# A change to a kernel

A Trainium2 kernel in raw Bass. Each change is traced through the code before it is run; then its result is given, and at the end why.

## The inputs

From the reference program:

~~~python
kernel_name = 'mk_adaln_d2_jaxref_r8_de5c29'
~~~

The reference program's inputs, by name, type and shape:

~~~text
L0_attn_x: float32 [2, 1024, 128]
L0_attn_Wq: float32 [128, 128]
L0_attn_Wk: float32 [128, 128]
L0_attn_Wv: float32 [128, 128]
L0_attn_Wo: float32 [128, 128]
L0_ffn_gamma1: float32 [128]
L0_ffn_Wq: float32 [128, 128]
L0_ffn_bq: float32 [128]
L0_ffn_Wdown: float32 [128, 64]
L0_ffn_bdown: float32 [64]
L0_ffn_Wup: float32 [64, 256]
L0_ffn_bup: float32 [256]
L0_ffn_Wo: float32 [128, 128]
L0_ffn_bo: float32 [128]
L0_ffn_gamma2: float32 [128]
L0_ffn_Wg: float32 [128, 8]
L0_ffn_bg: float32 [8]
L0_ffn_We: float32 [8, 128, 128]
L0_c: float32 [2, 128]
L0_wmod: float32 [128, 768]
L1_attn_Wq: float32 [128, 128]
L1_attn_bq: float32 [128]
L1_attn_Wk: float32 [128, 128]
L1_attn_bk: float32 [128]
L1_attn_Wv: float32 [128, 128]
L1_attn_bv: float32 [128]
L1_attn_Wo: float32 [128, 128]
L1_attn_bo: float32 [128]
L1_attn_Wqs: float32 [3, 8]
L1_attn_bqs: float32 [3]
L1_attn_Wks: float32 [3, 8]
L1_attn_bks: float32 [3]
L1_attn_Wvs: float32 [3, 8]
L1_attn_bvs: float32 [3]
L1_attn_temp: float32 []
L1_ffn_Wg: float32 [4, 128, 4]
L1_ffn_bg: float32 [4, 4]
L1_ffn_W1: float32 [4, 128, 512]
L1_ffn_b1: float32 [4, 512]
L1_ffn_W2: float32 [4, 512, 128]
L1_ffn_b2: float32 [4, 128]
L1_c: float32 [2, 128]
L1_wmod: float32 [128, 768]
~~~

## The kernel

This version passes the check below. Parts that the changes do not touch are left out, as marked.

~~~python
from contextlib import ExitStack
import numpy as np
import concourse.bass as bass
from concourse import mybir
P = 128
B, S, D = 2, 1024, 128
H, HD = 16, 8
TB = S // P
T = B * TB
PAIRS = H // 2
LN0, LNF, LN1, LNG = range(4)
SCALED = [LN0, LN1, LNG]
U = B * PAIRS
RING = 4
L = 64
E0 = 8
E1, F1, R1 = 4, 512, 4
X1 = 16
FC = F1 // P
G = 4
GT = T // G
BIG = 1e30
ALU = mybir.AluOpType
ACT = mybir.ActivationFunctionType
# ... lines 25 to 30 stand in the diff
C_END = 1336
VPAD = 24
# ... lines 33 to 49 left out
def build(nc, io, out):
    ctx = ExitStack()
    with ctx:
        def sb(name, shape, dt=F32):
            return ctx.enter_context(nc.sbuf_tensor(name, shape, dt))
        def sem(name):
            return ctx.enter_context(nc.semaphore(name))
        PS = ctx.enter_context(nc.psum_tensor("PS", [P, 8, 512], F32))
        X = sb("X", [P, T, D])
        HX = sb("HX", [P, T, D])
        XH = sb("XH", [P, T, D])
        hT = sb("hT", [P, T * P])
        CST = sb("CST", [P, C_END])
        IDB = sb("IDB", [P, P], BF16)
        ISB = sb("ISB", [P, 3, 2, P], BF16)
        ONES = sb("ONES", [1, P])
        STAT = sb("STAT", [P, T, 6])
        ST1, ST2, ST3, ST4 = (sb(f"ST{n}", [P, T]) for n in range(1, 5))
        IDF = CST[:, C_ID:C_ID + P]
# ... lines 69 to 88 left out
        HXF = HX[:, :, :].rearrange("p t d -> p (t d)")
        SCB = HXF[:, 0:4 * P].rearrange("p (l b n) -> p l b n", l=2, b=B)
        MODC = sb("MODC", [P, 2, 4, B])
        MODR = sb("MODR", [P, 2, B, 4, D])
        SGN = HXF[:, 4 * P:8 * P].rearrange("p (l b n) -> p l b n", l=2, b=B)
        FW = sb("FW", [P, 3, P])
# ... lines 95 to 107 stand in the diff
        BG1 = sb("BG1", [P, R1, E1])
        W1 = sb("W1", [P, E1, F1])
        W2 = sb("W2", [P, E1, FC, D])
        B1 = sb("B1", [P, E1, FC])
        B2C = sb("B2C", [P, E1])
# ... lines 113 to 118 stand in the diff
        VA = keep.enter_context(nc.sbuf_tensor("VA", [P, VPAD + T * 2 * P + 8], F32))
        ZERO = keep.enter_context(nc.sbuf_tensor("ZERO", [2 * HD, S], BF16))
        VV = VA[:, VPAD:VPAD + T * 2 * P].rearrange("p (t u c) -> p t u c", t=T, u=PAIRS)
        over = ExitStack()
        def att(name, shape, dt=F32):
# ... lines 124 to 132 stand in the diff
        NMA = att("NMA", [P, 2, 2, TB])
        NMB = att("NMB", [P, 2, 2, TB])
        NM = att("NM", [P, 2, 2, TB])
        NMR = att("NMR", [P, 2, TB])
        NMP = att("NMP", [P, 2, 2, 3, TB], BF16)
# ... lines 138 to 143 stand in the diff
        TC = PBF[:, 3 * 512:5 * 512].rearrange("p (r n) -> p r n", r=2)
        TR = PBF[:, 5 * 512:8 * 512].rearrange("p (r n) -> p r n", r=3)
        AS = HXF[:, 0:1024].rearrange("p (r n) -> p r n", r=2)
        PT = HXF[:, 1024:2048].rearrange("p (r n) -> p r n", r=2)
        DCM = HXF.rearrange("p (b c n) -> p b c n", b=B, c=TB)
        over.close()
        over = ExitStack()
# ... lines 151 to 156 left out
        SRC = over.enter_context(nc.sbuf_tensor("SRC", [P, 4, 2 * H], F32))
        SSQ = over.enter_context(nc.sbuf_tensor("SSQ", [P, T], F32))
# ... lines 159 to 178 stand in the diff
        s = {n: sem(n) for n in names}
        for l in range(2):
            for n in """hT_psum hT_copied proj_psum proj_read v_copied a_copied
                tile_ready high_ready rest_ready mid_ready parts_ready mx_full mx_reduced nm_ready nm_step nm_split nm_psum
                nm_copied st_full exp_done pv_done o_copied dc_ready rb_psum norm_done o_psum o_added
                qk_in_0 qk_in_1 qk_in_2 qk_in_3 m_in_0 m_in_1 o_out_0 o_out_1""".split():
                s[f"{n}{l}"] = sem(f"{n}{l}")
# ... lines 186 to 192 stand in the diff
        sched = [schedule(True), schedule(False)]
        def group(g):
            return slice(512 * g, 512 * g + 512)
# ... lines 196 to 296 left out
        def _(sp):
# ... lines 298 to 309 left out
            for l in range(2):
# ... lines 311 to 339 left out
                if l == 0:
                    sp.wait_ge(s["pool_init"], POOL_INIT)
# ... lines 342 to 352 left out
            for x in range(X1):
                sp.wait_ge(s["g_cw"], x + 1)
                for e in range(E1):
# ... lines 356 to 361 stand in the diff
                             CWD[x % 2].rearrange("e n -> (e n)").partition_broadcast(P)).then_inc(s[f"g_cw_in_{x % 2}"], 16)
            for g in range(G):
                sp.wait_ge(s["g_fin"], g + 1)
                sp.dma_start(out.rearrange("b (t p) d -> p (b t) d", p=P)[:, GT * g:GT * g + GT, :], X[:, GT * g:GT * g + GT, :])\
                    .then_inc(s["out_done"], 16)
            sp.wait_ge(s["out_done"], 16 * G)
        @block.tensor
        def _(pe):
            mm = nc.tensor.matmul
            tr = nc.tensor.transpose
# ... lines 372 to 376 left out
            mm(PS[:, 2, 16:16 + HD + 1], CST[0:3, C_R3:C_R3 + P], WS9[:, :], start=True, stop=True).then_inc(s["rep_ready"], 1)
# ... lines 378 to 397 left out
            def transpose_tokens(src, full, copied, after):
                sm, value = after
                for g in range(G):
                    pe.wait_ge(sm, value(g))
                    if g >= 2:
                        pe.wait_ge(copied, g - 1)
                    for t in range(GT):
                        last = tr(PS[:, g % 2, P * t:P * t + P], src(GT * g + t), IDF)
                    last.then_inc(full, 1)
# ... lines 407 to 430 left out
            def attention(l):
# ... lines 432 to 493 left out
                for u in range(U):
                    for g, (half, j, q0) in enumerate(granules):
# ... lines 496 to 500 left out
                        if half == 1:
                            if j:
# ... lines 503 to 515 stand in the diff
                    pe.wait_ge(*{"h": (s["f_h"], g + 1), "o": (s["f_out"], 2 * g + 2), "n": (s["f_x2"], g + 1)}[what])
                    if n:
                        pe.wait_ge(s["f_turned"], n)
                    src = HX if what == "n" else XH
# ... lines 520 to 531 left out
                def qkv(t):
# ... lines 533 to 535 left out
                    bank = 6 + t % 2
# ... lines 537 to 552 left out
                def out_product(g):
                    pe.wait_ge(s["f_turned"], turn_at["o", g] + 1)
                    bank_one("o", g)
                    mm(PS[:, 1, :], ONES[0:1, :], FB[0:1, :].unsqueeze(1).broadcast_to([1, GT, P]), start=True, stop=False)
                    for t in range(GT):
                        at = 512 * g + P * t
                        last = mm(PS[:, 1, P * t:P * t + P], hT[:, at:at + P], FW[:, 2, :], start=False, stop=t == GT - 1)
                    last.then_inc(s["f_o"], 1)
# ... lines 561 to 649 left out
                pe.wait_ge(s["f_mix"], E0 * T)
            for l in range(2):
# ... lines 652 to 654 left out
                project(l)
# ... lines 656 to 678 stand in the diff
                return mm(o, wh, xh, start=False, stop=stop)
            def up(x, e):
                tok = slice(512 * (x % G), 512 * (x % G) + 512)
                for f in range(FC):
# ... lines 683 to 693 stand in the diff
                    at = (FC * e + f) % (2 * FC)
# ... lines 695 to 728 stand in the diff
            finish(G - 1)
        @block.scalar
        def _(act):
            A = nc.scalar.activation
            EPS5, EPS6 = EPS[:, 0:1], EPS[:, 1:2]
            steps = [0]
            def alink(ins):
                steps[0] += 1
                ins.then_inc(s["act_step"], 1)
                act.wait_ge(s["act_step"], steps[0])
            def root(z, g):
                four = slice(GT * g, GT * g + GT)
                act.wait_ge(s["ln_var"], G * z + g + 1)
                A(ST3[:, four], ST2[:, four], ACT.Sqrt, scale=1.0 / D, bias=EPS5).then_inc(s["ln_std"], 1)
            def standardise(z, g):
                act.wait_ge(s["ln_scale"], G * SCALED.index(z) + g + 1)
                for t in range(GT * g, GT * g + GT):
                    last = A(XH[:, t, :], X[:, t, :], ACT.Identity, scale=ST1[:, t:t + 1], bias=ST2[:, t:t + 1])
                last.then_inc(s["ln_xhat"], 1)
# ... lines 748 to 762 left out
                def middle(i):
                    act.wait_ge(s[f"rest_ready{l}"], i + 1)
                    A(part(l, i, 1), temp(l, i, TR), ACT.Copy).then_inc(s[f"mid_ready{l}"], 1)
# ... lines 766 to 819 left out
            def copy_hT(full, copied, scale=None, bias=None):
                for g in range(G):
                    act.wait_ge(full, g + 1)
                    if scale is None:
                        A(hT[:, 512 * g:512 * g + 512], PS[:, g % 2, :], ACT.Copy).then_inc(copied, 1)
                    elif bias is None:
                        A(hT[:, 512 * g:512 * g + 512], PS[:, g % 2, :], ACT.Copy, scale=scale(g)).then_inc(copied, 1)
                    else:
                        A(hT[:, 512 * g:512 * g + 512], PS[:, g % 2, :], ACT.Identity, scale=scale(g), bias=bias(g))\
                            .then_inc(copied, 1)
# ... lines 830 to 934 left out
            for l in range(2):
# ... lines 936 to 942 left out
                copy_hT(s[f"hT_psum{l}"], s[f"hT_copied{l}"],
                        scale=lambda g: MODC[:, l, 1, 2 * g // G:2 * g // G + 1], bias=lambda g: MODC[:, l, 0, 2 * g // G:2 * g // G + 1])
                project(l)
# ... lines 946 to 962 stand in the diff
                    act.wait_ge(s["g_up"], k + 1)
                    if k >= FC:
                        act.wait_ge(s["g_lo"], k - FC + 1)
                    A(HMF[:, f, :], PS[:, 2 + f, :], ACT.Gelu_apprx_tanh, bias=B1[:, e, f:f + 1])
                    if f == 0 and E1 * x + e >= 2:
                        act.wait_ge(s["g_y"], E1 * x + e - 1)
                    A(HMH[:, k % (2 * FC), :], PS[:, 2 + f, :], ACT.Gelu_apprx_tanh, bias=B1[:, e, f:f + 1])\
                        .then_inc(s["g_gelu"], 1)
            def tanh(x):
                t = slice(GT * (x % G), GT * (x % G) + GT)
# ... lines 973 to 988 stand in the diff
            step_n = [0]
            def link(ins):
                step_n[0] += 1
                ins.then_inc(s["dve_step"], 1)
                dve.wait_ge(s["dve_step"], step_n[0])
            def batch_row(l, b, k):
                return MODR[:, l, b, k, :].unsqueeze(1).broadcast_to([P, TB, D])
            def statistics(z, g):
                four = slice(GT * g, GT * g + GT)
                for t in range(GT * g, GT * g + GT):
                    last = V.bn_stats(STAT[:, t, :], X[:, t, :])
                link(last)
                V.tensor_tensor(ST1[:, four], STAT[:, four, 1], STAT[:, four, 4], ALU.subtract)
                V.tensor_tensor(ST2[:, four], STAT[:, four, 2], STAT[:, four, 5], ALU.add)
                link(V.tensor_tensor(ST4[:, four], STAT[:, four, 1], STAT[:, four, 4], ALU.add))
                V.tensor_scalar(ST4[:, four], ST4[:, four], 0.5, None, ALU.mult)
                link(V.tensor_tensor(ST1[:, four], ST1[:, four], ST1[:, four], ALU.mult))
                V.scalar_tensor_tensor(ST2[:, four], ST1[:, four], D / 4.0, ST2[:, four], ALU.mult, ALU.add).then_inc(s["ln_var"], 1)
            def scales(z, g):
# ... lines 1008 to 1010 left out
                V.scalar_tensor_tensor(ST2[:, four], ST4[:, four], -1.0, ST1[:, four], ALU.mult, ALU.mult).then_inc(s["ln_scale"], 1)
            def all_statistics(z, g):
                statistics(z, g)
                if g:
                    scales(z, g - 1)
                if g == G - 1:
# ... lines 1017 to 1024 stand in the diff
                def tile(i):
# ... lines 1026 to 1028 left out
                    src = PS[:, 2 + k % 6, :]
                    dve.wait_ge(s[f"proj_psum{l}"], k + 1)
                    if l == 0:
                        tok = slice(512 * (g % 2), 512 * (g % 2) + 512)
                        V.tensor_tensor(dst, src, COS[:, tok], ALU.mult).then_inc(s["proj_read0"], 1)
                        dve.wait_ge(s["proj_psum0"], k + 2)
                        V.tensor_tensor(TC[:, i % 2, :], PS[:, 2 + (k + 1) % 6, :], SIN[:, tok], ALU.mult).then_inc(s["proj_read0"], 1)
                        dve.wait_ge(s["proj_read0"], freed[0][g, x + "r"][1])
                        V.tensor_tensor(dst, dst, TC[:, i % 2, :], ALU.add).then_inc(s["tile_ready0"], 1)
# ... lines 1038 to 1067 left out
            def attention(l):
                granules, chunks = sched[l]
                nch = len(chunks)
                tasks, at = small_tasks[l]
                def reduce(v, n):
                    i, c, a, w = chunks[n]
                    bank = (4, 5, 7)[at["mx", v, n] % 3]
# ... lines 1075 to 1084 left out
                    else:
                        V.tensor_reduce(dst[:, v % 2, a, i:i + 1], PS[:, bank, 0:w], AX.X, ALU.max).then_inc(s[f"mx_reduced{l}"], 1)
                for v in range(U):
                    for n in range(nch):
                        reduce(v, n)
                    dve.wait_ge(s[f"mx_reduced{l}"], (v + 1) * nch)
# ... lines 1091 to 1105 stand in the diff
                    dve.wait_ge(s["ln_std"], G * LNF + g + 1)
                    link(V.reciprocal(ST1[:, four], ST3[:, four]))
# ... lines 1108 to 1111 left out
                    V.tensor_tensor(HX[:, four, :], HX[:, four, :], group_row(b, 1), ALU.add).then_inc(s["f_mod"], 1)
                def group_row(b, k):
                    return MODR[:, 0, b, k, :].unsqueeze(1).broadcast_to([P, GT, D])
                def root_inverse(n):
                    four = slice(GT * (n % G), GT * (n % G) + GT)
                    dve.wait_ge(s["f_rms"], n + 1)
                    V.reciprocal(RRM[:, four], RMS[:, four]).then_inc(s["f_rrms"], 1)
# ... lines 1119 to 1154 left out
                def normalised(p):
                    dve.wait_ge(s["f_acc_c"], p + 1)
                    V.tensor_tensor(XH[:, 2 * p:2 * p + 2, :].rearrange("p t (h d) -> p (t h) d", h=H),
                                    PS[:, 4 + p % 2, 0:256].rearrange("p (x d) -> p x d", d=HD),
                                    to3(SRC[:, p % 4, :], HD), ALU.mult).then_inc(s["f_out"], 1)
# ... lines 1160 to 1315 left out
            for l in range(2):
                if l == 0:
# ... lines 1318 to 1326 left out
                    V.tensor_scalar(MR[:, :, 2, :], MR[:, :, 2, :], 1.0, None, ALU.add).then_inc(s["rows_final"], 1)
# ... lines 1328 to 1331 left out
                else:
                    link(V.tensor_tensor(BO1[:, :], BO1[:, :], BSX[0:1, 0, :], ALU.add))
                    for b in range(B):
                        last = V.tensor_tensor(BOG[:, b, :], BO1[:, :], MODR[0:1, 1, b, 0, :], ALU.mult)
# ... lines 1336 to 1352 stand in the diff
                return GW[:, t, 0:E1], GW[:, t, E1:2 * E1]
# ... lines 1354 to 1360 stand in the diff
                V.tensor_tensor(CMP[:, :, :, :], other, mine, ALU.is_gt)
                link(V.tensor_tensor(CEQ[:, :, :, :], other, mine, ALU.is_equal))
            def rank(x):
                lw, th = chooser(x)
                link(V.tensor_tensor(CEQ[:, :, :, :], CEQ[:, :, :, :], TIE, ALU.mult))
                link(V.tensor_tensor(CMP[:, :, :, :], CMP[:, :, :, :], CEQ[:, :, :, :], ALU.add))
                link(V.tensor_reduce(th, CMP[:, :, :, :], AX.X, ALU.add))
            def middle(x):
                lw, th = chooser(x)
                link(V.tensor_scalar(SELE[:, :, :], th, 1.5, None, ALU.is_lt))
                link(V.tensor_tensor(SELL[:, :, :], SELE[:, :, :], lw, ALU.mult))
                link(V.tensor_reduce(GW2[:, 0:GT], SELL[:, :, :], AX.X, ALU.add))
            def distances(x):
                lw, th = chooser(x)
                link(V.tensor_scalar(GW2[:, 0:GT], GW2[:, 0:GT], 0.5, None, ALU.mult))
                link(V.tensor_tensor(th, lw, to3(GW2[:, 0:GT], E1), ALU.subtract))
                dve.sem_inc(s["g_tanh_in"], 1)
            def chosen(x):
                lw, th = chooser(x)
                dve.wait_ge(s["g_tanh"], x + 1)
                link(V.tensor_scalar(th, th, 0.5, 0.5, ALU.mult, ALU.add))
                V.tensor_tensor(lw, th, SELE[:, :, :], ALU.mult).then_inc(s["g_cw"], 1)
            def low(x, e, f):
                k = 16 * x + FC * e + f
                at = k % (2 * FC)
                dve.wait_ge(s["g_gelu"], k + 1)
                V.tensor_tensor(HML[:, at, :], HMF[:, f, :], HMH[:, at, :].bitcast(F32), ALU.subtract).then_inc(s["g_lo"], 1)
            def weigh(x, e):
                n = E1 * x + e
                dve.wait_ge(s["g_y"], n + 1)
                if e == 0:
                    dve.wait_ge(s[f"g_cw_in_{x % 2}"], 16 * (x // 2 + 1))
                if n >= 2:
                    dve.wait_ge(s["g_acc"], n - 1)
                V.scalar_tensor_tensor(YS[:, e % 2, :], PS[:, 6 + e % 2, :], B2C[:, e:e + 1], CWB[:, x % 2, e, :], ALU.add, ALU.mult)\
                    .then_inc(s["g_y_read"], 1)
            def finish(g):
                dve.wait_ge(s["g_last"], g + 1)
                t = slice(GT * g, GT * g + GT)
                link(V.tensor_tensor(FIN[:, :, :], PS[:, 1, :].rearrange("p (t d) -> p t d", t=GT),
# ... lines 1401 to 1447 stand in the diff
                    low(x + 1, 0, 3)
# ... lines 1449 to 1451 left out
        def _(pool):
            Q = nc.gpsimd
# ... lines 1454 to 1471 left out
            def gate_products():
# ... lines 1473 to 1478 left out
                for v in range(2):
                    def laid(ap):
                        return ap.rearrange("p (d h) -> p h d", h=H) if v == 0 else ap.rearrange("p (h d) -> p h d", h=H)
                    up = WUB[:, P:3 * P].rearrange("p (h e) -> p h e", h=H)
# ... lines 1483 to 1487 left out
                pool.wait_ge(s["experts_loaded"], 96)
# ... lines 1489 to 1494 stand in the diff
                    steps[0] += 1
                    ins.then_inc(s[f"nm_step{l}"], 1)
                    pool.wait_ge(s[f"nm_step{l}"], steps[0])
                for i in range(len(tiles[l])):
                    pool.wait_ge(s[f"mid_ready{l}"], i + 1)
                    Q.tensor_tensor(part(l, i, 2), temp(l, i, TR), part(l, i, 1), ALU.subtract).then_inc(s[f"parts_ready{l}"], 1)
                if l == 0:
                    gate_products()
                for v in range(U):
# ... lines 1504 to 1508 left out
                    nlink(Q.tensor_tensor(NMR[:, :, :], m, p[:, :, 0, :], ALU.add))
# ... lines 1510 to 1515 stand in the diff
                        pool.wait_ge(s["f_x2"], g + 1)
                        if g:
                            pool.wait_ge(s["f_xg"], g)
# ... lines 1519 to 1548 stand in the diff
        'L1_attn_bv', 'L1_attn_Wo', 'L1_attn_bo', 'L1_attn_Wqs', 'L1_attn_bqs', 'L1_attn_Wks', 'L1_attn_bks', 'L1_attn_Wvs',
# ... lines 1550 to 1578 left out
    at = np.arange(P) % 4
# ... lines 1580 to 1601 left out
~~~

## The check

Each version is built for the chip and then run in the instruction-level simulator with its race detector on. The run must end, and the outputs must be finite and agree with the reference within bounds. A version can fail by a data race, a semaphore race, a deadlock, NaN or inf, wrong values, a read of memory that it has not written, or a refusal by the build. The simulator fills memory that was never written with NaN and refuses most reads of bytes that still belong to an earlier tile. The race detector takes semaphore waits and drains, with what follows from them, as order. Queue order serves between TensorE's matmuls and transposes, except in the row-tile case below; on another engine it does not order a compute instruction's write after an earlier compute instruction's read, whatever the distance. It also counts as data races, when nothing orders them, two engines on one PSUM bank and 32-partition quadrant, reads included; two matmuls from different row tiles of one tiling mode into one bank and quadrant; and two Pool instructions in which different Q7 cores both read or both write the same 16 partitions, the cores being counted from each operand's start partition. A wait on an engine's compute instruction covers its earlier compute instructions. Most reads of SBUF or PSUM bytes last written under another tensor's name are refused, padding included.

## Change 1, to the kernel above

~~~diff
--- before.py
+++ after.py
@@ -25,6 +25,7 @@
 AX = mybir.AxisListType
 F32 = mybir.dt.float32
 F32R = mybir.dt.float32r
+I32 = mybir.dt.int32
 BF16 = mybir.dt.bfloat16
 C_ID, C_HM, C_REP, C_TIE, C_MSK, C_BLK, C_IS, C_MQ, C_MS, C_R3, C_HC = \
     0, 128, 144, 272, 288, 296, 424, 680, 936, 1192, 1320
@@ -95,13 +96,11 @@
         WUB = sb("WUB", [L + 1, 3 * D])
         WUX = sb("WUX", [L + 1, 2, 3 * D])
         WQX = sb("WQX", [P, 2, D])
-        LT = sb("LT", [L + 1, T * P])
         FB = sb("FB", [1, P])
         FCOL = sb("FCOL", [P, 3])
         WG0 = sb("WG0", [P, E0])
         BG0 = sb("BG0", [P, E0])
         WE = sb("WE", [P, E0, D])
-        WEG = sb("WEG", [P, B, E0, D])
         WOG = sb("WOG", [P, 2, B, D])
         BOG = sb("BOG", [1, B, D])
         WG1 = sb("WG1", [P, R1, E1])
@@ -113,6 +112,11 @@
         GW = sb("GW", [P, T, E0])
         GW2 = sb("GW2", [P, T])
         GW3 = sb("GW3", [P, T])
+        over = ExitStack()
+        LT = over.enter_context(nc.sbuf_tensor("LT", [L + 1, T * P], F32))
+        WEG = over.enter_context(nc.sbuf_tensor("WEG", [P, B, E0, D], F32))
+        over.close()
+        CTH, CTL = (sb(n, [P, T * P], F32R) for n in ("CTH", "CTL"))
         keep = ExitStack()
         QT = keep.enter_context(nc.sbuf_tensor("QT", [P, RING, S], BF16))
         KT = keep.enter_context(nc.sbuf_tensor("KT", [P, RING, S], BF16))
@@ -124,9 +128,9 @@
             return over.enter_context(nc.sbuf_tensor(name, shape, dt))
         QP = att("QP", [P, 3, T * P], BF16)
         KP = att("KP", [P, 3, T * P], BF16)
+        CSV = att("CSV", [P, 3 * 1024])
         PB = att("PB", [P, 4, 2, 512])
         OT = att("OT", [P, 2, 512])
-        CSV = att("CSV", [P, 3 * 1024])
         CAUSAL = att("CAUSAL", [P, 512])
         COS, SIN = CSV[:, 0:S], CSV[:, S:2 * S]
         SVP = CSV[0:H, :].bitcast(BF16).rearrange("p (k n) -> p k n", k=3)
@@ -138,6 +142,9 @@
         NMT = att("NMT", [48, 2, P], BF16)
         DC = att("DC", [P, B, P])
         DR = att("DR", [P, B, P])
+        FIN = att("FIN", [P, GT, D])
+        CMP, CEQ = (att(n, [P, GT, E1, E1]) for n in ("CMP", "CEQ"))
+        SELE, SELL = (att(n, [P, GT, E1]) for n in ("SELE", "SELL"))
         PBF = PB[:, :, :, :].rearrange("p a b c -> p (a b c)")
         WMOD = PBF[:, 0:12 * D].rearrange("p (l n) -> p l n", l=2)
         TA = PBF[:, 0:3 * 512].rearrange("p (r n) -> p r n", r=3)
@@ -159,20 +166,22 @@
         RMS = over.enter_context(nc.sbuf_tensor("RMS", [P, T], F32))
         RRM = over.enter_context(nc.sbuf_tensor("RRM", [P, T], F32))
         over.close()
+        over = ExitStack()
+        W1H, W1L = (over.enter_context(nc.sbuf_tensor(n, [P, E1, F1], F32R)) for n in ("W1H", "W1L"))
+        W2H, W2L = (over.enter_context(nc.sbuf_tensor(n, [P, E1, FC, D], F32R)) for n in ("W2H", "W2L"))
+        over.close()
         keep.close()
-        W1H, W1L = (sb(n, [P, E1, F1], F32R) for n in ("W1H", "W1L"))
-        W2H, W2L = (sb(n, [P, E1, FC, D], F32R) for n in ("W2H", "W2L"))
-        CTH, CTL = (sb(n, [P, T * P], F32R) for n in ("CTH", "CTL"))
         HMH, HML = (sb(n, [P, 2 * FC, 512], F32R) for n in ("HMH", "HML"))
         XF = XH[:, :, :].rearrange("p t d -> p (t d)")
         HMF = XF.rearrange("p (r n) -> p r n", r=FC)
         HF = HX[:, :, :].rearrange("p t d -> p (t d)")
         YS = HF[:, 1024:2048].rearrange("p (r n) -> p r n", r=2)
-        CWB = sb("CWB", [P, 2, E1, 512])
-        FIN = sb("FIN", [P, GT, D])
+        XN = HF[:, 0:1024].rearrange("p (t d) -> p t d", t=TB)
+        CWB = PBF.rearrange("p (x e n) -> p x e n", x=2, e=E1)
         CWD = nc.dram_tensor("chosen", (2, E1, 512), F32).ap()
-        CMP, CEQ = (sb(n, [P, GT, E1, E1]) for n in ("CMP", "CEQ"))
-        SELE, SELL = (sb(n, [P, GT, E1]) for n in ("SELE", "SELL"))
+        spread_bank, out_bank, turned_bank = (4, 5, 1, 0), (7, 4, 1, 0), (5, 4, 1, 0)
+        def logits_bank(x):
+            return {0: 7, 2: 1}.get(x, 0)
         names = """small_loaded later_loaded experts_loaded weights_transposed weights_copied
             rep_ready bd_ready w3_ready w3_copied wr_ready rope_loaded silu_exp silu_ready mod_ready mod_rows_copied
             mod_final dve_step pool_passed pool_init out_done""".split()
@@ -186,7 +195,7 @@
         for n in """ln_var ln_std ln_scale ln_xhat act_step rows_final wog_ready weg_ready wux_ready x_loaded_0 x_loaded_1 f_mod f_rms f_rrms
             f_h f_turn f_turned f_lat f_lat_copied f_qkv f_qkv_copied f_a f_acc_a f_sub f_exp f_c f_acc_c f_out f_o f_x2
             f_gate f_gexp_in f_gexp f_xg f_y f_mix g_hT g_hT_copied g_high g_split g_lg g_tanh_in g_tanh g_cw
-            g_cw_out g_cw_in_0 g_cw_in_1 g_up g_gelu g_lo g_y g_y_read g_acc g_cur g_last g_last_added g_fin g_step g_pstep""".split():
+            g_cw_out g_cw_in_0 g_cw_in_1 g_up g_gelu g_lo g_y g_y_read g_acc g_start g_cur g_last g_last_added g_fin g_step g_pstep""".split():
             s[n] = sem(n)
         def to3(ap, n):
             return ap.unsqueeze(2).broadcast_to([ap.shape[0], ap.shape[1], n])
@@ -356,6 +365,8 @@
                     sp.dma_start(CWD[x % 2, e, :].rearrange("(t p) -> p t", p=P), GW[:, GT * (x % G):GT * (x % G) + GT, e],
                                  allow_slow_non_contiguous=True).then_inc(s["g_cw_out"], 16)
                 sp.wait_ge(s["g_cw_out"], 16 * E1 * (x + 1))
+                if x == 0:
+                    sp.wait_ge(s["pv_done1"], U * TB)
                 if x >= 2:
                     sp.wait_ge(s["g_y_read"], E1 * (x - 1))
                 sp.dma_start(CWB[:, x % 2, :, :].rearrange("p e n -> p (e n)"),
@@ -503,13 +514,65 @@
                                 values(u, j - 1)
                             elif u:
                                 values(u - 1, TB - 1)
+                        if l == 1:
+                            first_batch(U * ng - u * ng - g)
                 values(U - 1, TB - 1)
                 pe.wait_ge(s[f"exp_done{l}"], U * ng)
-                for b in range(B):
+                for b in range(B if l == 0 else 0):
                     pe.wait_ge(s[f"dc_ready{l}"], b + 1)
                     for e in range(2):
                         mm(PS[:, 2 * b + e, :], CST[:, C_BLK:C_BLK + P], DCM[:, b, 4 * e:4 * e + 4, :].rearrange("p c n -> p (c n)"),
                            start=True, stop=True).then_inc(s[f"rb_psum{l}"], 1)
+            def spread(g):
+                b, e = g // 2, g % 2
+                pe.wait_ge(s["dc_ready1"], b + 1)
+                if g == 0:
+                    pe.wait_ge(s["mx_reduced1"], U * len(sched[1][1]))
+                    pe.wait_ge(s["nm_copied1"], U)
+                if g == 3:
+                    pe.wait_ge(s["g_tanh_in"], 2)
+                mm(PS[:, spread_bank[g], :], CST[:, C_BLK:C_BLK + P], DCM[:, 0, 4 * e:4 * e + 4, :].rearrange("p c n -> p (c n)"),
+                   start=True, stop=True).then_inc(s["rb_psum1"], 1)
+            def out_product(g):
+                pe.wait_ge(s["norm_done1"], 2 if g == 1 else g + 1)
+                b, bank = g // 2, out_bank[g]
+                mm(PS[:, bank, :], ONES[0:1, :], BOG[0:1, b, :].unsqueeze(1).broadcast_to([1, GT, P]), start=True, stop=False)
+                for t in range(GT):
+                    at = 512 * g + P * t
+                    last = mm(PS[:, bank, P * t:P * t + P], hT[:, at:at + P], WOG[:, 1, b, :], start=False, stop=t == GT - 1)
+                last.then_inc(s["o_psum1"], 1)
+            def turn_tokens(g):
+                pe.wait_ge(s["ln_xhat"], G * SCALED.index(LNG) + g + 1)
+                pe.wait_ge(s["o_added1"], (1, 2, 3, 4)[g])
+                for t in range(GT * g, GT * g + GT):
+                    src = XH[:, t, :] if t < TB else XN[:, t - TB, :]
+                    last = tr(PS[:, turned_bank[g], P * (t % GT):P * (t % GT) + P], src, IDF)
+                last.then_inc(s["g_hT"], 1)
+            def logits(x):
+                if x < G:
+                    pe.wait_ge(s["g_start"], x + 1)
+                else:
+                    pe.wait_ge(s["g_cur"], x - G + 1)
+                o = PS[:, logits_bank(x), 0:E1 * GT]
+                for t in range(GT):
+                    at = 512 * (x % G) + P * t
+                    last = mm(o[:, E1 * t:E1 * t + E1], hT[:, at:at + P], WG1[:, x // G, :], start=True, stop=True)
+                last.then_inc(s["g_lg"], 1)
+            def first_batch(left):
+                if left == 18:
+                    spread(0)
+                if left == 17:
+                    spread(1)
+                if left == 14:
+                    out_product(0)
+                if left == 13:
+                    out_product(1)
+                if left == 5:
+                    turn_tokens(0)
+                if left == 4:
+                    turn_tokens(1)
+                if left == 1:
+                    logits(0)
             def heads():
                 def turn(what, g):
                     n = turn_at[what, g]
@@ -656,23 +719,17 @@
                 attention(l)
                 if l == 0:
                     pe.wait_ge(s["wog_ready"], 1)
-                for g in range(G):
-                    pe.wait_ge(s[f"norm_done{l}"], g + 1)
-                    if g >= 2:
-                        pe.wait_ge(s[f"o_added{l}"], g - 1)
-                    b = g * GT // TB
-                    for t in range(GT):
-                        o = PS[:, 4 + g % 2, P * t:P * t + P]
-                        at = 512 * g + P * t
-                        last = mm(o, hT[:, at:at + P], WOG[:, l, b, :], start=True, stop=l == 0)
-                        if l == 1:
-                            last = mm(o, ONES[0:1, :], BOG[0:1, b, :], start=False, stop=True)
-                    last.then_inc(s[f"o_psum{l}"], 1)
-                if l == 0:
+                    for g in range(G):
+                        pe.wait_ge(s["norm_done0"], g + 1)
+                        if g >= 2:
+                            pe.wait_ge(s["o_added0"], g - 1)
+                        b = g * GT // TB
+                        for t in range(GT):
+                            at = 512 * g + P * t
+                            last = mm(PS[:, 4 + g % 2, P * t:P * t + P], hT[:, at:at + P], WOG[:, 0, b, :], start=True, stop=True)
+                        last.then_inc(s["o_psum0"], 1)
                     heads()
-            transpose_tokens(lambda t: XH[:, t, :], s["g_hT"], s["g_hT_copied"], (s["ln_xhat"], lambda g: G * SCALED.index(LNG) + g + 1))
-            pe.wait_ge(s["g_hT_copied"], G)
-            pe.wait_ge(s["g_split"], 1)
+            pe.wait_ge(s["g_split"], 2 * E1)
             def product(o, wh, wl, xh, xl, start, stop):
                 mm(o, wh, xl, start=start, stop=False)
                 mm(o, wl, xh, start=False, stop=False)
@@ -683,11 +740,17 @@
                     k = 16 * x + FC * e + f
                     if k >= FC:
                         pe.wait_ge(s["g_gelu"], k - FC + 1)
+                    elif f == 2:
+                        pe.wait_ge(s["g_hT_copied"], 2)
                     product(PS[:, 2 + f, :], W1H[:, e, P * f:P * f + P], W1L[:, e, P * f:P * f + P],
                             CTH[:, tok], CTL[:, tok], True, True).then_inc(s["g_up"], 1)
             def down(x, e):
                 n = E1 * x + e
-                if n >= 2:
+                if n == 0:
+                    pe.wait_ge(s["o_copied1"], U)
+                elif n == 1:
+                    pe.wait_ge(s["g_tanh_in"], 1)
+                else:
                     pe.wait_ge(s["g_y_read"], n - 1)
                 for f in range(FC):
                     pe.wait_ge(s["g_lo"], FC * n + f + 1)
@@ -695,34 +758,41 @@
                     last = product(PS[:, 6 + e % 2, :], W2H[:, e, f, :], W2L[:, e, f, :], HMH[:, at, :], HML[:, at, :],
                                    f == 0, f == FC - 1)
                 last.then_inc(s["g_y"], 1)
-            def logits(x):
-                pe.wait_ge(s["g_cur"], x + 1)
-                o = PS[:, int(x == 1), 0:E1 * GT]
-                for t in range(GT):
-                    at = 512 * (x % G) + P * t
-                    last = mm(o[:, E1 * t:E1 * t + E1], hT[:, at:at + P], WG1[:, x // G, :], start=True, stop=True)
-                last.then_inc(s["g_lg"], 1)
             def finish(g):
-                pe.wait_ge(s["g_cur"], X1 + g + 1)
+                pe.wait_ge(s["g_cur"], X1 - G + g + 1)
                 if g:
                     pe.wait_ge(s["g_last_added"], g)
                 for t in range(GT):
                     last = tr(PS[:, 1, P * t:P * t + P], hT[:, 512 * g + P * t:512 * g + P * t + P], IDF)
                 last.then_inc(s["g_last"], 1)
-            logits(0)
+            up(0, 0)
             logits(1)
-            up(0, 0)
             for x in range(X1):
                 up(x, 1)
+                if x == 1:
+                    turn_tokens(2)
                 down(x, 0)
-                if x + 2 < X1:
+                if x == 1:
+                    turn_tokens(3)
+                if 2 <= x < X1 - 2:
                     logits(x + 2)
                 up(x, 2)
+                if x == 0:
+                    spread(2)
+                    spread(3)
+                if x == 1:
+                    logits(2)
                 down(x, 1)
                 if x > X1 - G:
                     finish(x - 1 - X1 + G)
                 up(x, 3)
+                if x == 0:
+                    out_product(2)
                 down(x, 2)
+                if x == 0:
+                    out_product(3)
+                if x == 1:
+                    logits(3)
                 if x + 1 < X1:
                     up(x + 1, 0)
                 down(x, 3)
@@ -946,17 +1016,15 @@
                 attention(l)
                 if l == 0:
                     heads()
-            for g in range(G):
-                root(LNG, g)
-                if g:
-                    standardise(LNG, g - 1)
-            standardise(LNG, G - 1)
-            act.wait_ge(s["norm_done1"], G)
-            A(W1H[:, :, :].rearrange("p e n -> p (e n)"), W1[:, :, :].rearrange("p e n -> p (e n)"), ACT.Copy)
-            A(W2H[:, :, :, :].rearrange("p e f n -> p (e f n)"), W2[:, :, :, :].rearrange("p e f n -> p (e f n)"), ACT.Copy)\
-                .then_inc(s["g_high"], 1)
-            copy_hT(s["g_hT"], s["g_hT_copied"],
-                    scale=lambda g: MODC[:, 1, 3, 2 * g // G:2 * g // G + 1], bias=lambda g: MODC[:, 1, 2, 2 * g // G:2 * g // G + 1])
+            def normalised(g):
+                act.wait_ge(s["ln_scale"], G * SCALED.index(LNG) + 1)
+                for t in range(GT * g, GT * g + GT):
+                    last = A(XN[:, t - TB, :], X[:, t, :], ACT.Identity, scale=ST1[:, t:t + 1], bias=ST2[:, t:t + 1])
+                last.then_inc(s["ln_xhat"], 1)
+            def keep_tokens(g):
+                act.wait_ge(s["g_hT"], g + 1)
+                A(hT[:, 512 * g:512 * g + 512], PS[:, turned_bank[g], :], ACT.Identity,
+                  scale=MODC[:, 1, 3, g // 2:g // 2 + 1], bias=MODC[:, 1, 2, g // 2:g // 2 + 1]).then_inc(s["g_hT_copied"], 1)
             def gelu(x, e):
                 for f in range(FC):
                     k = 16 * x + FC * e + f
@@ -973,16 +1041,27 @@
                 act.wait_ge(s["g_tanh_in"], x + 1)
                 A(GW[:, t, E1:2 * E1], GW[:, t, E1:2 * E1], ACT.Tanh).then_inc(s["g_tanh"], 1)
             tanh(0)
-            tanh(1)
             gelu(0, 0)
             for x in range(X1):
                 gelu(x, 1)
+                if x == 0:
+                    tanh(1)
+                if x == 1:
+                    keep_tokens(2)
+                if x == 2:
+                    tanh(3)
                 gelu(x, 2)
-                if x + 2 < X1:
+                if x == 1:
+                    keep_tokens(3)
+                    tanh(2)
+                if 2 <= x < X1 - 2:
                     tanh(x + 2)
                 gelu(x, 3)
                 if x + 1 < X1:
                     gelu(x + 1, 0)
+                if x == 0:
+                    normalised(2)
+                    normalised(3)
         @block.vector
         def _(dve):
             V = nc.vector
@@ -1017,8 +1096,8 @@
                     scales(z, g)
             def residual(l, g):
                 dve.wait_ge(s[f"o_psum{l}"], g + 1)
-                t = slice(GT * g, GT * g + GT)
-                V.tensor_tensor(X[:, t, :], X[:, t, :], PS[:, 4 + g % 2, :].rearrange("p (t d) -> p t d", t=GT), ALU.add)\
+                t, bank = slice(GT * g, GT * g + GT), out_bank[g] if l else 4 + g % 2
+                V.tensor_tensor(X[:, t, :], X[:, t, :], PS[:, bank, :].rearrange("p (t d) -> p t d", t=GT), ALU.add)\
                     .then_inc(s[f"o_added{l}"], 1)
                 dve.wait_ge(s[f"o_added{l}"], g + 1)
             def project(l):
@@ -1091,15 +1170,47 @@
                     lo = 4 if l == 0 else 0
                     V.tensor_tensor(NM[:, v % 2, :, lo:TB], NMA[:, v % 2, :, lo:TB], NMB[:, v % 2, :, lo:TB], ALU.max)\
                         .then_inc(s[f"nm_ready{l}"], 1)
-                for b in range(B):
-                    for n in range(2):
-                        dve.wait_ge(s[f"o_out_{n}{l}"], 48 * (PAIRS // 2) * (b + 1))
-                    link(V.reciprocal(DR[:, b, :], DC[:, b, :]))
-                    V.tensor_tensor(DCM[:, b, :, :], DR[:, b, :].unsqueeze(1).broadcast_to([P, TB, P]),
-                                    to3(CST[:, C_MSK:C_MSK + TB], P), ALU.mult).then_inc(s[f"dc_ready{l}"], 1)
-                for g in range(G):
-                    dve.wait_ge(s[f"rb_psum{l}"], g + 1)
-                    V.tensor_tensor(hT[:, group(g)], hT[:, group(g)], PS[:, g, :], ALU.mult).then_inc(s[f"norm_done{l}"], 1)
+            def denominators(l, b):
+                for n in range(2):
+                    dve.wait_ge(s[f"o_out_{n}{l}"], 48 * (PAIRS // 2) * (b + 1))
+                link(V.reciprocal(DR[:, b, :], DC[:, b, :]))
+                V.tensor_tensor(DCM[:, b * (1 - l), :, :], DR[:, b, :].unsqueeze(1).broadcast_to([P, TB, P]),
+                                to3(CST[:, C_MSK:C_MSK + TB], P), ALU.mult).then_inc(s[f"dc_ready{l}"], 1)
+            def divided(l, g):
+                bank = spread_bank[g] if l else g
+                dve.wait_ge(s[f"rb_psum{l}"], g + 1)
+                V.tensor_tensor(hT[:, group(g)], hT[:, group(g)], PS[:, bank, :], ALU.mult).then_inc(s[f"norm_done{l}"], 1)
+            def inverse_roots(b):
+                t = slice(TB * b, TB * b + TB)
+                v, y, w = ST2[:, t], ST1[:, t], ST3[:, t]
+                dve.wait_ge(s["ln_var"], G * LNG + 2 * b + 2)
+                link(V.tensor_scalar(v, v, 1.0 / D, 1e-5, ALU.mult, ALU.add))
+                link(V.tensor_scalar(y.bitcast(I32), v.bitcast(I32), 1, None, ALU.logical_shift_right))
+                link(V.tensor_scalar(y.bitcast(I32), y.bitcast(I32), -1.0, 1597463007.0, ALU.mult, ALU.add))
+                for _ in range(3):
+                    link(V.tensor_tensor(w, v, y, ALU.mult))
+                    link(V.scalar_tensor_tensor(w, w, -0.5, y, ALU.mult, ALU.mult))
+                    link(V.scalar_tensor_tensor(y, w, 1.5, y, ALU.add, ALU.mult))
+            def first_batch():
+                denominators(1, 0)
+                divided(1, 0)
+                divided(1, 1)
+                for g in range(2):
+                    residual(1, g)
+                    statistics(LNG, g)
+                inverse_roots(0)
+                for g in range(2):
+                    for t in range(GT * g, GT * g + GT):
+                        last = V.tensor_scalar(XH[:, t, :], X[:, t, :], ST4[:, t:t + 1], ST1[:, t:t + 1], ALU.subtract, ALU.mult)
+                    last.then_inc(s["ln_xhat"], 1)
+                for g in range(2):
+                    dve.wait_ge(s["g_hT"], g + 1)
+                    V.tensor_scalar(hT[:, group(g)], PS[:, turned_bank[g], :], MODC[:, 1, 3, 0:1], MODC[:, 1, 2, 0:1], ALU.mult, ALU.add)\
+                        .then_inc(s["g_hT_copied"], 1)
+                    if g == 0:
+                        dve.wait_ge(s["g_hT_copied"], 1)
+                        link(V.tensor_copy(CTH[:, group(0)], hT[:, group(0)]))
+                        V.tensor_tensor(CTL[:, group(0)], hT[:, group(0)], CTH[:, group(0)].bitcast(F32), ALU.subtract).then_inc(s["g_start"], 1)
             def heads():
                 def modulated(g):
                     four, b = slice(GT * g, GT * g + GT), GT * g // TB
@@ -1336,17 +1447,14 @@
                     link(last)
                 project(l)
                 attention(l)
-                if l == 1:
+                if l == 0:
+                    for b in range(B):
+                        denominators(0, b)
                     for g in range(G):
-                        residual(1, g)
-                        all_statistics(LNG, g)
-                if l == 0:
+                        divided(0, g)
                     heads()
-            dve.wait_ge(s["g_high"], 1)
-            V.tensor_tensor(W1L[:, :, :].rearrange("p e n -> p (e n)"), W1[:, :, :].rearrange("p e n -> p (e n)"),
-                            W1H[:, :, :].rearrange("p e n -> p (e n)").bitcast(F32), ALU.subtract)
-            V.tensor_tensor(W2L[:, :, :, :].rearrange("p e f n -> p (e f n)"), W2[:, :, :, :].rearrange("p e f n -> p (e f n)"),
-                            W2H[:, :, :, :].rearrange("p e f n -> p (e f n)").bitcast(F32), ALU.subtract).then_inc(s["g_split"], 1)
+                else:
+                    first_batch()
             TIE = CST[:, C_TIE:C_TIE + 16].rearrange("p (e f) -> p e f", e=E1).unsqueeze(1).broadcast_to([P, GT, E1, E1])
             def chooser(x):
                 t = slice(GT * (x % G), GT * (x % G) + GT)
@@ -1354,7 +1462,7 @@
             def compare(x):
                 lw, th = chooser(x)
                 dve.wait_ge(s["g_lg"], x + 1)
-                link(V.tensor_tensor(lw, PS[:, int(x == 1), 0:E1 * GT].rearrange("p (t e) -> p t e", e=E1),
+                link(V.tensor_tensor(lw, PS[:, logits_bank(x), 0:E1 * GT].rearrange("p (t e) -> p t e", e=E1),
                                      BG1[:, x // G, :].unsqueeze(1).broadcast_to([P, GT, E1]), ALU.add))
                 mine = lw.unsqueeze(3).broadcast_to([P, GT, E1, E1])
                 other = lw.unsqueeze(2).broadcast_to([P, GT, E1, E1])
@@ -1401,47 +1509,81 @@
                                      MODR[:, 1, GT * g // TB, 3, :].unsqueeze(1).broadcast_to([P, GT, D]), ALU.mult))
                 dve.sem_inc(s["g_last_added"], 1)
                 V.tensor_tensor(X[:, t, :], X[:, t, :], FIN[:, :, :], ALU.add).then_inc(s["g_fin"], 1)
-            for x in range(2):
-                compare(x)
-                rank(x)
-                middle(x)
-                distances(x)
-                chosen(x)
-            for f in range(FC):
-                low(0, 0, f)
+            compare(0)
+            rank(0)
+            middle(0)
+            distances(0)
+            low(0, 0, 0)
+            low(0, 0, 1)
+            chosen(0)
+            low(0, 0, 2)
+            low(0, 0, 3)
             for x in range(X1):
-                more, choose = x + 1 < X1, x + 2 < X1
+                more, choose = x + 1 < X1, 1 <= x < X1 - 2 and (x + 2 if x > 1 else 2)
                 low(x, 1, 0)
                 low(x, 1, 1)
-                if x:
+                if x == 0:
+                    compare(1)
+                    rank(1)
+                else:
                     weigh(x - 1, 3)
+                if x == 2:
+                    compare(3)
+                    rank(3)
                 low(x, 1, 2)
+                if x in (0, 2):
+                    middle(x + 1)
+                    distances(x + 1)
                 low(x, 1, 3)
+                if x == 0:
+                    denominators(1, 1)
+                if x == 2:
+                    chosen(3)
                 low(x, 2, 0)
-                if choose:
-                    compare(x + 2)
+                if x == 0:
+                    chosen(1)
+                if choose and x > 1:
+                    compare(choose)
                 low(x, 2, 1)
                 weigh(x, 0)
-                if choose:
-                    rank(x + 2)
+                if choose and x > 1:
+                    rank(choose)
                 low(x, 2, 2)
-                if choose:
-                    middle(x + 2)
+                if choose and x > 1:
+                    middle(choose)
                 low(x, 2, 3)
-                if choose:
-                    distances(x + 2)
+                if x == 0:
+                    divided(1, 2)
+                    divided(1, 3)
+                if x == 1:
+                    compare(2)
+                    rank(2)
+                if choose and x > 1:
+                    distances(choose)
                 low(x, 3, 0)
+                if x == 1:
+                    middle(2)
+                    distances(2)
                 low(x, 3, 1)
                 weigh(x, 1)
+                if x == 0:
+                    residual(1, 2)
+                    statistics(LNG, 2)
                 if choose:
-                    chosen(x + 2)
+                    chosen(choose)
                 low(x, 3, 2)
                 if x > X1 - G:
                     finish(x - 1 - X1 + G)
                 low(x, 3, 3)
+                if x == 0:
+                    residual(1, 3)
+                    statistics(LNG, 3)
                 if more:
                     low(x + 1, 0, 0)
                     low(x + 1, 0, 1)
+                if x == 0:
+                    inverse_roots(1)
+                    V.scalar_tensor_tensor(ST2[:, TB:T], ST4[:, TB:T], -1.0, ST1[:, TB:T], ALU.mult, ALU.mult).then_inc(s["ln_scale"], 1)
                 weigh(x, 2)
                 if more:
                     low(x + 1, 0, 2)
@@ -1489,6 +1631,13 @@
                 for b in range(B):
                     last = Q.tensor_tensor(WEG[:, b, :, :], WE[:, :, :], MODR[:, 0, b, 3, :].unsqueeze(1).broadcast_to([P, E0, D]), ALU.mult)
                 last.then_inc(s["weg_ready"], 1)
+            def weights_low(n):
+                e = n % E1
+                pool.wait_ge(s["g_high"], n + 1)
+                if n < E1:
+                    Q.tensor_tensor(W1L[:, e, :], W1[:, e, :], W1H[:, e, :].bitcast(F32), ALU.subtract).then_inc(s["g_split"], 1)
+                else:
+                    Q.tensor_tensor(W2L[:, e, :, :], W2[:, e, :, :], W2H[:, e, :, :].bitcast(F32), ALU.subtract).then_inc(s["g_split"], 1)
             for l in range(2):
                 steps = [0]
                 def nlink(ins):
@@ -1510,6 +1659,18 @@
                     nlink(Q.tensor_scalar(p[:, :, 1, :], NMR[:, :, :], -1.0, None, ALU.mult))
                     nlink(Q.tensor_tensor(NMR[:, :, :], NMR[:, :, :], p[:, :, 1, :], ALU.add))
                     Q.tensor_scalar(p[:, :, 2, :], NMR[:, :, :], -1.0, None, ALU.mult).then_inc(s[f"nm_split{l}"], 1)
+                    if l == 1 and v == U - 3:
+                        for r in range(RING):
+                            pool.wait_ge(s[f"qk_in_{r}1"], 16 * 15 * (U // RING))
+                        for e in range(E1):
+                            Q.tensor_copy(W1H[:, e, :], W1[:, e, :]).then_inc(s["g_high"], 1)
+                        for e in range(E1):
+                            Q.tensor_copy(W2H[:, e, :, :], W2[:, e, :, :]).then_inc(s["g_high"], 1)
+                        for e in range(2):
+                            weights_low(e)
+                    if l == 1 and v == U - 2:
+                        for e in range(2, 2 * E1):
+                            weights_low(e)
                 if l == 0:
                     for g in range(G):
                         four = slice(GT * g, GT * g + GT)
@@ -1519,30 +1680,34 @@
                         plink(Q.tensor_tensor(XG[:, :, :], HX[:, four, :], MODR[:, 0, GT * g // TB, 3, :].unsqueeze(1).broadcast_to([P, GT, D]),
                                               ALU.mult))
                         Q.tensor_tensor(X[:, four, :], X[:, four, :], XG[:, :, :], ALU.add).then_inc(s["f_xg"], 1)
+            steps = [0]
             def parts(g):
-                tok = slice(512 * g, 512 * g + 512)
+                tok = group(g)
+                steps[0] += 1
                 Q.tensor_copy(CTH[:, tok], hT[:, tok]).then_inc(s["g_pstep"], 1)
-                return tok
-            for g in range(G):
+                pool.wait_ge(s["g_pstep"], steps[0])
+                return Q.tensor_tensor(CTL[:, tok], hT[:, tok], CTH[:, tok].bitcast(F32), ALU.subtract)
+            def first_parts(g):
                 pool.wait_ge(s["g_hT_copied"], g + 1)
-                tok = parts(g)
-                pool.wait_ge(s["g_pstep"], g + 1)
-                Q.tensor_tensor(CTL[:, tok], hT[:, tok], CTH[:, tok].bitcast(F32), ALU.subtract).then_inc(s["g_cur"], 1)
+                parts(g).then_inc(s["g_start"], 1)
+            first_parts(1)
             for x in range(X1):
-                tok = slice(512 * (x % G), 512 * (x % G) + 512)
+                tok = group(x % G)
                 for e in range(E1):
                     n = E1 * x + e
                     pool.wait_ge(s["g_y_read"], n + 1)
                     if n:
                         pool.wait_ge(s["g_acc"], n)
                     Q.tensor_tensor(hT[:, tok], hT[:, tok], YS[:, e % 2, :], ALU.add).then_inc(s["g_acc"], 1)
+                if x == 0:
+                    first_parts(2)
                 pool.wait_ge(s["g_acc"], E1 * x + E1)
                 if x + G < X1:
-                    parts(x % G)
-                    pool.wait_ge(s["g_pstep"], x + G + 1)
-                    Q.tensor_tensor(CTL[:, tok], hT[:, tok], CTH[:, tok].bitcast(F32), ALU.subtract).then_inc(s["g_cur"], 1)
+                    parts(x % G).then_inc(s["g_cur"], 1)
                 else:
                     pool.sem_inc(s["g_cur"], 1)
+                if x == 0:
+                    first_parts(3)
 _INS = ['L0_attn_x', 'L0_attn_Wq', 'L0_attn_Wk', 'L0_attn_Wv', 'L0_attn_Wo', 'L0_ffn_gamma1', 'L0_ffn_Wq', 'L0_ffn_bq',
         'L0_ffn_Wdown', 'L0_ffn_bdown', 'L0_ffn_Wup', 'L0_ffn_bup', 'L0_ffn_Wo', 'L0_ffn_bo', 'L0_ffn_gamma2', 'L0_ffn_Wg',
         'L0_ffn_bg', 'L0_ffn_We', 'L0_c', 'L0_wmod', 'L1_attn_Wq', 'L1_attn_bq', 'L1_attn_Wk', 'L1_attn_bk', 'L1_attn_Wv',
~~~

### Trace

1. Hunks in order.
- I32 is added. LT and WEG move into a closed stack, and CTH and CTL (8 KiB each) reuse that space. CSV moves before PB.
- FIN, CMP, CEQ, SELE and SELL join the att area. W1H, W1L, W2H and W2L (8 KiB each) overlay the start of the att area. CWB becomes a view of PB, and XN a view of HX 0:1024.
- Bank tables are added: spread (4,5,1,0), out (7,4,1,0), turned (5,4,1,0), logits 7,0,1,0,0... Semaphore g_start is new.
- SP gains a wait on pv_done1.
- PE gets spread, out_product, turn_tokens and logits, spread over attention(1) and expert trips 0 and 1.
- ACT gets normalised and keep_tokens, and the tanh calls move.
- DVE gets first_batch, inverse_roots and interleaved compare calls.
- Pool gets the weight splits in v=13 and v=14, and first_parts.

2. Space. W1H..W2L take 32 KiB over QP (12), KP (12) and the first 8 KiB of CSV. The att area grows by about 3 KiB, while the permanent area loses the weight split, CWB and FIN. The total has unseen terms (lines 69-88 among them), but the change does not raise it.

3. Is W1H written while QP or KP is still read? Pool waits `qk_in_{r}1` at `16 * 15 * (U // RING)`, the full count for each ring slot, so those DMA reads are over. The other readers of SVP are left out. HMH and HML lie on QT, KT and VA. The first gelu waits g_up, which PE raises after all attention matmuls, so that closes.

4. CWB over PB: `sp.wait_ge(s["pv_done1"], U * TB)` precedes the first CWB DMA, and PB is then dead. DCM[:, 0] is rewritten by denominators(1,1) only after DVE has waited rb_psum1 = 2. XN overwrites it only after ln_scale 9, which follows norm_done1 4 in DVE order.

5. inverse_roots: v = ST2/128 + 1e-5, then the shift, then magic constant minus the half. The fp32 rounding of an integer near 1e9 costs some tens of units, which three Newton steps absorb. Every step is linked. ST4 holds the mean. ln_xhat goes 8, then 10 from DVE, then 12 from ACT. ln_scale goes 8 to 9, and the wait is 4*2+1 = 9. The counts agree.

6. Banks in attention(1). spread(0) and spread(1) use 4 and 5 after mx_reduced1 and nm_copied1 are full. out_product(0) uses 7. out_product(1) uses 4 after norm_done1 2. turn 0 uses 5, and turn 1 uses 4 after o_added1 2. logits(0) uses 7 after g_start 1. up(0,0) reaches bank 4 only after g_hT_copied 2, and down(0,1) reaches bank 7 after g_tanh_in 1. The placement of the nm tasks before left = 18 is left out, so no deadlock can be shown from it.

7. Trip x=0, deadlock check. DVE chosen(0) needs tanh(0), which is first on ACT. ACT tanh(1) sits after gelu(0,1). DVE distances(1) follows low(0,1,2), which needs g_gelu 7, already issued. spread(2) waits dc_ready1 2, behind low(0,1,3). residual(1,2) waits out_product(2), which PE issues after up(0,3). That needs g_gelu 12 and so g_lo 8, which is present. residual(1,3) waits out_product(3), after down(0,2), which needs g_lo 12. All of these move forward.

8. g_start: DVE makes 1. Pool's first_parts(1) waits g_hT_copied 2, which DVE raises after its g_start instruction, so increment 2 cannot come first. g_cur now counts from 1 at x=0, and logits(4) waits 4-4+1 = 1. That count is right for the data in hT and CTH.

9. Banks 0 and 1 on later trips. turn 2 (bank 1) waits o_added1 3, and turn 3 (bank 0) waits 4. logits(2), bank 1, waits g_start 3, behind keep_tokens(2). logits(3), bank 0, waits g_start 4, behind keep_tokens(3). Is logits(3) read before logits(4) overwrites it? `{0: 7, 2: 1}.get(x, 0)` gives bank 0 for both 3 and 4, columns 0:16.

10. PE order: logits(3) is issued in x=1 after down(1,2). Then come up(2,0), down(1,3), and in x=2 up(2,1), down(2,0), and `if 2 <= x < X1 - 2: logits(x + 2)`, which is logits(4). Its only own wait is g_cur 1, raised by Pool at the end of trip 0.
 DVE order: at the end of x=1 it does low(2,0,0), low(2,0,1), weigh(1,2), and then the rest of low(2,0,.). In x=2 it does low(2,1,0), low(2,1,1), weigh(1,3), and then `if x == 2: compare(3)`, which reads bank 0.

11. Can an inherited wait order compare(3) before logits(4)?
 - down(2,0) has n=8. Its g_y_read wait is 7, which is weigh(1,2) (n=6). Its last g_lo wait is 4*8+3+1 = 36, which is low(2,0,3).
 - Both stand before low(2,1,0) (count 37) in DVE order, hence before compare(3).
 - up(2,1) has k = 36..39 and waits g_gelu 33..36. The gelu for k=35 itself needs g_lo 32.
 - ACT reaches tanh(3), which depends on distances(3), only after gelu(2,1) (g_gelu 40). PE has not waited for that.
 - The Pool signal g_cur 1 is two trips old.
 No path exists. TensorE may write bank 0 on partitions 0-127 while VectorE reads it or before it has read it. The Trainium skill's PSUM page says such an overlap raises a collision and is not arbitrated. In the check it is an unordered pair on the same bytes.

12. Does the same hold later? For logits(5), down(3,0) waits g_lo 52, low(3,0,3), and compare(4) stands in x=2 after low(2,2,0), so that is ordered. The hole comes from compare(3) standing one trip late while logits(4) keeps its old place. For logits(3), its wait on g_start 4 lies behind residual(1,3) and so behind compare(1), which is ordered.

13. finish uses bank 1. It is last read by compare(2) in x=1, long before x=13, so that closes. Weight low parts: PE waits g_split 8, and Pool gives 4+4.

14. Weighing: the layout, counts and first-trip waits hold. The one uncovered access is logits(4) into bank 0 against compare(3), unordered on every schedule in the happens-before sense. If the timing also goes badly, the logits of group 3 would be lost, but the race detector speaks first. The forecast is a data race on PSUM bank 0.

Verdict before the run: it fails with a data race (chance of passing: 7 in 100).

### Result

The version deadlocked.

~~~text
DeadlockException: Deadlock detected!
simulate(): machine quiescent with 36 timeline(s) still parked — deadlock:
  core 0 I-11004: parked on SemWait { wait: SyncWait { sync_type: semaphore, id: 231, ant_name: Some("g_tanh_in"), wait_mode: sem_ge_imm, wait_value: Some(3), wait_reg: None }, receive_overhead_ns: 8 }
  core 0 I-15493: parked on SemWait { wait: SyncWait { sync_type: semaphore, id: 238, ant_name: Some("g_gelu"), wait_mode: sem_ge_imm, wait_value: Some(29), wait_reg: None }, receive_overhead_ns: 7 }
  core 0 I-17027: parked on SemWait { wait: SyncWait { sync_type: semaphore, id: 241, ant_name: Some("g_y_read"), wait_mode: sem_ge_imm, wait_value: Some(6), wait_reg: None }, receive_overhead_ns: 8 }
  core 0 I-7022: parked on SemWait { wait: SyncWait { sync_type: semaphore, id: 238, ant_name: Some("g_gelu"), wait_mode: sem_ge_imm, wait_value: Some(29), wait_reg: None }, receive_overhead_ns: 29 }
[cut]
~~~

## Trying a fix

ACT waits for `g_tanh_in` 3, which is `tanh(2)` in trip x=1, placed before `gelu(1, 3)`. The third increment comes from `distances(2)`. The change put `low(x, 3, 0)` in front of it: k = 16+12 = 28, so DVE waits for `g_gelu` 29, which only `gelu(1, 3)` raises. That closes the cycle. The other `g_gelu` 29 fits PE in `up(2, 0)`, and `g_y_read` 6 fits Pool behind `weigh(1, 1)`; the message is cut. A repair must finish `distances(2)` before `low(1, 3, 0)`, the order later trips use; moving `tanh(2)` behind `gelu(1, 3)` would also serve. Steps 10 to 12 name a second fault that remains: `logits(4)` is unordered with `compare(3)` in bank 0. Bank 1 is free, since `g_lo` 36 follows `compare(2)`.

~~~diff
--- before.py
+++ after.py
@@ -182,5 +182,5 @@
         spread_bank, out_bank, turned_bank = (4, 5, 1, 0), (7, 4, 1, 0), (5, 4, 1, 0)
         def logits_bank(x):
-            return {0: 7, 2: 1}.get(x, 0)
+            return {0: 7, 2: 1, 4: 1}.get(x, 0)
         names = """small_loaded later_loaded experts_loaded weights_transposed weights_copied
             rep_ready bd_ready w3_ready w3_copied wr_ready rope_loaded silu_exp silu_ready mod_ready mod_rows_copied
@@ -1559,10 +1559,9 @@
                     compare(2)
                     rank(2)
+                    middle(2)
+                    distances(2)
                 if choose and x > 1:
                     distances(choose)
                 low(x, 3, 0)
-                if x == 1:
-                    middle(2)
-                    distances(2)
                 low(x, 3, 1)
                 weigh(x, 1)
~~~

`distances(2)` now needs only `logits(2)` and work up to `low(1, 2, 3)`, so `tanh(2)` and then `gelu(1, 3)` can run. `logits(4)` in bank 1 follows `compare(2)` through `g_lo` 36. `logits(5)` in bank 0 follows `compare(3)` through `g_lo` 52. No count or space total changes. What remains is a hidden race in the left-out attention lines or in the reused memory, or the accuracy of the integer root seed. Chance of passing: 80 in 100.

The patched version passed the check.

The run confirms that the build and check accept both edits together; it tested neither alone, and the patched version was not run on a chip. The move of `middle(2)` and `distances(2)` cures the deadlock. It gives up one small interleaving, because `middle(2)` and `distances(2)` now stand wholly before `low(1, 3, 0)`. The bank move adds no wait. No run had reported the race, so the need for that edit rests on the recounted order.

## Why change 1 failed

The deciding rule comes from the code and the Trainium skill's PSUM page: the ScalarE and VectorE queues are strict FIFO, so neither engine can pass its blocked wait. A chip would hang too. Before the change every choosing trip put `distances(x + 2)` ahead of `low(x, 3, 0)`, and `compare(3)` stood in trip 1, so it was ordered before `logits(4)`.

The trace in hindsight. Step 7 went wrong by its reach. It ran the deadlock check for trip `x = 0` only and ended "All of these move forward", yet trips 1 and 2 place the chooser calls differently. Step 9 touched `keep_tokens(3)` without looking at the `tanh(2)` printed directly below it. Setting ScalarE's `tanh(2)`, `gelu(x, 3)` beside VectorE's `low(x, 3, 0)`, `distances(2)` would have shown the cycle.

The race in steps 10 and 11 recounts correctly. The patched version does not have it: `logits(4)` writes bank 1, and bank 0 is next written by `logits(5)`, after `compare(3)`. The false part is step 14, "the race detector speaks first": the run stops in trip 1, before `logits(4)` of trip 2.

To carry over. When a software pipeline is re-interleaved with special cases per trip, pair each wait with its producer on the other engine for every special trip, and check that the producer does not stand, directly or through a third engine, behind a wait on something the first engine issues later.
